# A change to a kernel

A Trainium2 kernel in Tile. Each change is traced through the code before it is run; then its result is given, and at the end why.

## The inputs

From the reference program:

~~~python
kernel_name = 'mk_macaron_d1_jaxref_r4_a65c74'
~~~

The reference program's inputs, by name, type and shape:

~~~text
L0_attn_x: float32 [8, 1024, 256]
L0_attn_gamma_h: float32 [256]
L0_attn_wq_h: float32 [256, 512]
L0_attn_wkv_h: float32 [256, 1024]
L0_attn_wo_h: float32 [512, 256]
L0_attn_ln_g: float32 [256]
L0_attn_ln_b: float32 [256]
L0_attn_wqkv_l: float32 [256, 1536]
L0_attn_wo_l: float32 [512, 256]
L0_attn_rt_q: float32 [256]
L0_attn_rt_kv: float32 [256]
L0_ffn_router_w: float32 [256, 8]
L0_ffn_router_b: float32 [8]
L0_ffn_W1: float32 [8, 256, 128]
L0_ffn_b1: float32 [8, 128]
L0_ffn_W2: float32 [8, 128, 256]
L0_ffn_b2: float32 [8, 256]
~~~

## The kernel

This version passes the check below. Lines that stand in the diff are not repeated here, as marked.

~~~python
# ... lines 1 to 3 stand in the diff
from concourse import mybir
from concourse.bass import ts
from concourse.masks import make_identity
# ... lines 7 to 16 stand in the diff
KD = D // P
E, FE = 8, 128
H, DH, W = 8, 64, 64
INNER = H * DH
KI = INNER // P
NSEL = 256
HALF = 512
NPAD = N + 2 * W
# ... lines 25 to 30 stand in the diff
    tc: tile.TileContext,
    x: bass.AP,
    gamma_h: bass.AP,
    wq_h: bass.AP,
    wkv_h: bass.AP,
    wo_h: bass.AP,
    ln_g: bass.AP,
    ln_b: bass.AP,
    wqkv_l: bass.AP,
    wo_l: bass.AP,
    rt: bass.AP,
    router_w: bass.AP,
    router_b: bass.AP,
    w1: bass.AP,
    b1: bass.AP,
    w2: bass.AP,
    b2: bass.AP,
    out: bass.AP,
# ... lines 49 to 100 stand in the diff
    nc.gpsimd.affine_select(
        out=later,
        in_=later,
        compare_op=ALU.is_gt,
        fill=0.0,
        base=0,
# ... lines 107 to 133 stand in the diff
    def evict(dst, src):
        flip[0] ^= 1
        if flip[0]:
            nc.vector.tensor_copy(dst, src)
        else:
# ... lines 139 to 144 stand in the diff
        ve = two.tile([P, NT], F32, tag="ve", name=f"ve_{n}")
        rstd = two.tile([P, NT], F32, tag="rstd", name=f"rstd_{n}")
        for t in range(NT):
            nc.vector.bn_stats(st[:, t, :], src[:, t, :])
            nc.vector.bn_aggr(mv[:, t, :], st[:, t, :])
        nc.vector.tensor_scalar_add(ve, mv[:, :, 1], EPS)
        nc.gpsimd.tensor_tensor(rstd, ve, mhalf, op=ALU.pow)
        return mv, rstd
    def normalise(dst, src, mv, rstd, t):
# ... lines 154 to 287 stand in the diff
            for j in range(2):
                if mask is not None:
                    nc.tensor.matmul(
                        sim[:, j, :, :], half, mask, start=True, stop=False
                    )
                r = slice(j * DH, (j + 1) * DH)
                for c in range(2):
                    nc.tensor.matmul(
                        sim[:, j, c, :],
                        qT[r, 2 * g + c, q0 : q0 + P],
                        kT[r, 2 * g + c, k0 : k0 + 2 * P],
                        start=(mask is None),
                        stop=(mask is None or c == 1),
                    )
            nmax = three.tile([P, 4], F32, tag="nmax", name=f"nmax_{n}_{g}")
            nc.vector.tensor_reduce(
                nmax.rearrange("p (c j) -> p c j", c=2),
                sim.rearrange("p j c k -> p c j k"),
                axis=AX.X,
                op=ALU.max,
                negate=True,
            )
            a = two.tile([P, 4, 2 * P], F32, tag="a", name=f"a_{n}_{g}")
            asum = three.tile([P, 4], F32, tag="asum", name=f"asum_{n}_{g}")
# ... lines 312 to 318 stand in the diff
                        bias=nmax[:, i : i + 1],
                        accum_out=asum[:, i : i + 1],
                    )
            nc.vector.reciprocal(asum, asum)
            aT = []
            for kc in range(2):
                pa = bank(f"pa_{n}_{g}_{kc}")
                for i in range(4):
                    nc.tensor.transpose(pa[:, ts(i, P)], a[:, i, ts(kc, P)], ident)
                at = two.tile([P, 4, P], F32, tag=f"at{kc}", name=f"at_{n}_{g}_{kc}")
                evict(at.rearrange("p i q -> p (i q)"), pa)
                aT.append(at)
            for i in range(4):
                hh = slice((4 * g + i) * DH, (4 * g + i + 1) * DH)
                for kc in range(2):
                    nc.tensor.matmul(
                        pav[:, hh],
                        aT[kc][:, i, :],
                        v(kc)[:, hh],
                        start=(kc == 0),
                        stop=(kc == 1),
                    )
            quad = slice(4 * g * DH, 4 * (g + 1) * DH)
            nc.vector.tensor_tensor(
                lo[:, quad].rearrange("p (i d) -> p i d", d=DH),
                pav[:, quad].rearrange("p (i d) -> p i d", d=DH),
                asum.unsqueeze(2).to_broadcast([P, 4, DH]),
                op=ALU.mult,
            )
# ... lines 348 to 361 stand in the diff
                    1.0,
                    rt_sb[:, r, :],
                    op0=ALU.mult,
                    op1=ALU.mult,
                    accum_out=sc[:, r, t : t + 1],
                )
        n2 = two.tile([P, NT], F32, tag="n2", name=f"n2_{n}")
        nc.vector.tensor_tensor(n2, mv[:, :, 0], mv[:, :, 0], op=ALU.mult)
        nc.vector.tensor_tensor(n2, n2, mv[:, :, 1], op=ALU.add)
        nc.vector.tensor_scalar(n2, n2, float(D), 1e-24, op0=ALU.mult, op1=ALU.max)
        rn = two.tile([P, NT], F32, tag="rn", name=f"rn_{n}")
        nc.gpsimd.tensor_tensor(rn, n2, mhalf, op=ALU.pow)
        for t in range(NT):
            nc.vector.tensor_scalar_mul(x1[:, t, :], x1[:, t, :], rn[:, t : t + 1])
        rbuf = big.tile([P, BIG], F32, tag="big", name=f"rbuf_{n}")
        for r in range(2):
            for hf in range(2):
                pr = bank(f"pr_{n}_{r}_{hf}")
                for i in range(4):
                    t = 4 * hf + i
                    nc.tensor.matmul(
                        pr[:, ts(i, P)],
                        sc[:, r, t : t + 1].to_broadcast([P, P]),
                        ident,
                        start=True,
                        stop=True,
                    )
                evict(rbuf[:, r * N + hf * HALF : r * N + (hf + 1) * HALF], pr)
        above = two.tile([P, 2, NT], F32, tag="above", name=f"above_{n}")
        tied = two.tile([P, 2, NT], F32, tag="tied", name=f"tied_{n}")
        for r in (1, 0):
            row = rbuf[:, r * N : (r + 1) * N]
            for t in range(NT):
                s = sc[:, r, t : t + 1]
                j1 = two.tile([P, N], BF16, tag="cmp", name=f"cmp1_{n}_{r}_{t}")
                nc.vector.tensor_scalar(
                    j1,
                    row,
                    s,
                    0.0,
                    op0=ALU.is_gt,
                    op1=ALU.add,
                    accum_out=above[:, r, t : t + 1],
                )
                j2 = two.tile([P, N], BF16, tag="cmp", name=f"cmp2_{n}_{r}_{t}")
                nc.vector.scalar_tensor_tensor(
                    j2[:, t * P :],
                    row[:, t * P :],
                    s,
                    later[:, : N - t * P],
                    op0=ALU.is_equal,
                    op1=ALU.mult,
                    accum_out=tied[:, r, t : t + 1],
                )
        rank = two.tile([P, 2, NT], F32, tag="rank", name=f"rank_{n}")
        nc.vector.tensor_tensor(rank, above, tied, op=ALU.add)
        hbuf = big.tile([P, BIG], F32, tag="big", name=f"hbuf_{n}")
        zT = hbuf[:, :1024].rearrange("p (r k c) -> p r k c", r=2, k=KD)
        hqT = hbuf[:, 1024:2048].rearrange("p (c q) -> p c q", c=KI)
        hkT = hbuf[:, 2048:3072].rearrange("p (c q) -> p c q", c=KI)
        hv = hbuf[:, 3072:4096].rearrange("p (c i) -> p c i", c=2)
        hot = {}
        for r in (1, 0):
            hot[r] = rbuf[:, r * 2048 : (r + 1) * 2048].rearrange("p (t j) -> p t j", t=NT)
            for t in range(NT):
                nc.vector.tensor_scalar(
                    hot[r][:, t, :], iota_s, rank[:, r, t : t + 1], None, op0=ALU.is_equal
                )
            for k in range(KD):
                pz = bank(f"pz_{n}_{r}_{k}")
                for t in range(NT):
                    nc.tensor.matmul(
                        pz[:, :NSEL],
                        x1[:, t, ts(k, P)],
                        hot[r][:, t, :],
                        start=(t == 0),
                        stop=(t == NT - 1),
                    )
                nc.vector.tensor_scalar_mul(
                    zT[:, r, k, :], pz[:, :NSEL], gam16[:, k : k + 1]
                )
        hotT = one.tile([P, 2, N], F32, tag="hotT", name=f"hotT_{n}")
        for jc in range(2):
            for hf in range(2):
                pp = bank(f"pp_{n}_{jc}_{hf}")
                for i in range(4):
                    nc.tensor.transpose(
                        pp[:, ts(i, P)], hot[0][:, 4 * hf + i, ts(jc, P)], ident
                    )
                evict(hotT[:, jc, ts(hf, HALF)], pp)
        for c in range(KI):
            pq = bank(f"pq_{n}_{c}")
            for k in range(KD):
                nc.tensor.matmul(
                    pq[:, :NSEL],
                    wq_sb[:, k, ts(c, P)],
                    zT[:, 0, k, :],
                    start=(k == 0),
                    stop=(k == KD - 1),
                )
            nc.scalar.mul(hqT[:, c, :], pq[:, :NSEL], DH**-0.5)
            pk = bank(f"pk_{n}_{c}")
            for k in range(KD):
                nc.tensor.matmul(
                    pk[:, :NSEL],
                    wkv_sb[:, k, ts(c, P)],
                    zT[:, 1, k, :],
                    start=(k == 0),
                    stop=(k == KD - 1),
                )
            nc.vector.tensor_copy(hkT[:, c, :], pk[:, :NSEL])
        for jc in range(2):
            pv = bank(f"pv_{n}_{jc}")
            for k in range(KD):
                nc.tensor.matmul(
                    pv,
                    zT[:, 1, k, ts(jc, P)],
                    wkv_sb[:, k, INNER:],
                    start=(k == 0),
                    stop=(k == KD - 1),
                )
            evict(hv[:, jc, :], pv)
        ho = one.tile([P, 2, D], F32, tag="ho", name=f"ho_{n}")
        for qt in range(2):
            loT = attend(
                hqT, qt * P, hkT, 0, lambda kc: hv[:, kc, :], None, f"{n}h{qt}"
            )
            pho = bank(f"pho_{n}_{qt}")
            for c in range(KI):
                nc.tensor.matmul(
                    pho[:, :D],
                    loT[:, c, :],
                    woh_sb[:, c, :],
                    start=(c == 0),
                    stop=(c == KI - 1),
# ... lines 497 to 509 stand in the diff
        ho, hotT = heavy(x1, mv, n)
        v = big.tile([P, BIG], F32, tag="big", name=f"v_{n}")
        v = v.rearrange("p (s i) -> p s i", i=INNER)
        kT = big.tile([P, BIG], F32, tag="big", name=f"kT_{n}")
        kT = kT.rearrange("p (c m) -> p c m", c=KI)
        qT = big.tile([P, BIG], F32, tag="big", name=f"qT_{n}")
        qT = qT[:, : KI * N].rearrange("p (c m) -> p c m", c=KI)
        for s in range(NT + 1):
            pv = bank(f"lv_{n}_{s}")
            for k in range(KD):
                nc.tensor.matmul(
                    pv,
                    xT[:, k, ts(s, P)],
                    wqkv_sb[:, k, 2 * INNER :],
                    start=(k == 0),
                    stop=(k == KD - 1),
                )
            evict(v[:, s, :], pv)
        KC = NPAD // 3
        for c in range(KI):
            for m in range(3):
                pk = bank(f"lk_{n}_{c}_{m}")
                for k in range(KD):
                    nc.tensor.matmul(
                        pk[:, :KC],
                        wqkv_sb[:, k, INNER + c * P : INNER + (c + 1) * P],
                        xT[:, k, ts(m, KC)],
                        start=(k == 0),
                        stop=(k == KD - 1),
                    )
                evict(kT[:, c, ts(m, KC)], pk[:, :KC])
            for hf in range(2):
                pq = bank(f"lq_{n}_{c}_{hf}")
                for k in range(KD):
                    nc.tensor.matmul(
                        pq,
                        wqkv_sb[:, k, ts(c, P)],
                        xT[:, k, W + hf * HALF : W + (hf + 1) * HALF],
                        start=(k == 0),
# ... lines 549 to 554 stand in the diff
                qT,
                t * P,
# ... lines 557 to 563 stand in the diff
            for c in range(KI):
                nc.tensor.matmul(
                    po[:, :D], loT[:, c, :], wol_sb[:, c, :], start=(c == 0), stop=False
                )
            for jc in range(2):
                nc.tensor.matmul(
                    po[:, :D],
                    hotT[:, jc, ts(t, P)],
                    ho[:, jc, :],
# ... lines 573 to 589 stand in the diff
    from concourse.bass_utils import run_bass_kernel_spmd
    def rows(a):
        a = np.asarray(a)
        return a.reshape(-1, P, a.shape[-1]).transpose(1, 0, 2)
    def column(a):
        return np.asarray(a).reshape(-1, P).T
    at = {k[len("L0_attn_") :]: v for k, v in inputs.items() if k.startswith("L0_attn_")}
    ff = {k[len("L0_ffn_") :]: v for k, v in inputs.items() if k.startswith("L0_ffn_")}
    given = {
        "x": at["x"],
        "gamma_h": column(at["gamma_h"]),
        "wq_h": rows(at["wq_h"]),
        "wkv_h": rows(at["wkv_h"]),
        "wo_h": rows(at["wo_h"]),
        "ln_g": column(at["ln_g"]),
        "ln_b": column(at["ln_b"]),
        "wqkv_l": rows(at["wqkv_l"]),
        "wo_l": rows(at["wo_l"]),
        "rt": np.stack([np.asarray(at["rt_q"]), np.asarray(at["rt_kv"])]),
        "router_w": rows(ff["router_w"]),
        "router_b": ff["router_b"],
        "w1": np.asarray(ff["W1"]).reshape(E, KD, P, FE).transpose(2, 1, 0, 3),
        "b1": np.asarray(ff["b1"]).T,
        "w2": np.asarray(ff["W2"]).transpose(1, 0, 2),
        "b2": ff["b2"],
    }
    nc = bacc.Bacc("TRN2", target_bir_lowering=False, num_devices=1)
    arrays, args = {}, []
    for name, a in given.items():
        a = np.ascontiguousarray(a)
        arrays[f"in_{name}"] = a
        args.append(
            nc.dram_tensor(f"in_{name}", a.shape, mybir.dt.from_np(a.dtype), kind="ExternalInput").ap()
        )
    args.append(nc.dram_tensor("out_x", (B, N, D), F32, kind="ExternalOutput").ap())
    with tile.TileContext(nc) as tc:
        macaron(tc, *args)
    r = run_bass_kernel_spmd(nc, [arrays], core_ids=[0])
    return r.results[0]["out_x"]
~~~

## The check

Each version is built for the chip and then run in the instruction-level simulator with its race detector on. The run must end, and the outputs must be finite and agree with the reference within bounds. A version can fail by a data race, a semaphore race, a deadlock, NaN or inf, wrong values, a read of memory that it has not written, or a refusal by the build. The simulator fills memory that was never written with NaN and refuses most reads of bytes that still belong to an earlier tile. Tile gives a tile its slot at its first write; tiles of one tag take their slots in the order in which the code first writes them, while other ready work may be reordered; a deadlock over slots is found when the kernel is built.

## Change 1, to the kernel above

~~~diff
--- before.py
+++ after.py
@@ -1,3 +1,4 @@
+import math
 from contextlib import ExitStack
 import concourse.bass as bass
 import concourse.tile as tile
@@ -7,10 +8,15 @@
 from concourse._compat import with_exitstack
 F32 = mybir.dt.float32
 BF16 = mybir.dt.bfloat16
+I32 = mybir.dt.int32
 AF = mybir.ActivationFunctionType
 ALU = mybir.AluOpType
 AX = mybir.AxisListType
 PSUM = bass.MemoryType.PSUM
+DRAM = bass.MemoryType.DRAM
+SP = mybir.EngineType.SP
+SYNC = mybir.DependencyInfo(mybir.DependencyClass.Sync, mybir.DependencyReason.DATA)
+ISSUE = mybir.DependencyInfo(mybir.DependencyClass.NoSync, mybir.DependencyReason.DATA)
 P = 128
 B, N, D = 8, 1024, 256
 NT = N // P
@@ -25,6 +31,10 @@
 BIG = 4608
 EPS = 1e-5
 MASKED = -(2.0**100)
+G = 2
+GT = G * NT
+NS = 40
+WROW = KD * FE + D + 1
 @with_exitstack
 def macaron(
     ctx: ExitStack,
@@ -49,52 +59,57 @@
 ):
     nc = tc.nc
     cons = ctx.enter_context(tc.tile_pool(name="cons", bufs=1))
-    hpool = ctx.enter_context(tc.tile_pool(name="h", bufs=2))
+    rows = ctx.enter_context(tc.tile_pool(name="rows", bufs=2))
     big = ctx.enter_context(tc.tile_pool(name="big", bufs=3))
     one = ctx.enter_context(tc.tile_pool(name="one", bufs=1))
     two = ctx.enter_context(tc.tile_pool(name="two", bufs=2))
     three = ctx.enter_context(tc.tile_pool(name="three", bufs=3))
     psim = ctx.enter_context(tc.tile_pool(name="psim", bufs=2, space=PSUM))
     pmm = ctx.enter_context(tc.tile_pool(name="pmm", bufs=4, space=PSUM))
-    def load_h(b):
-        h = hpool.tile([P, NT, D], F32, tag="h", name=f"h{b}")
-        src = x[b].rearrange("(t p) d -> p t d", p=P)
-        for i in range(2):
-            nc.sync.dma_start(out=h[:, ts(i, NT // 2), :], in_=src[:, ts(i, NT // 2), :])
-        return h
-    h_next = load_h(0)
+    dram = ctx.enter_context(tc.tile_pool(name="dram", bufs=1, space=DRAM))
+    slots = ctx.enter_context(tc.tile_pool(name="slots", bufs=3, space=DRAM))
+    h_a = dram.tile([B, N, D], F32, tag="h_a", name="h_a")
+    h_b = dram.tile([B, N, D], F32, tag="h_b", name="h_b")
+    wpk = dram.tile([E, P, WROW], F32, tag="wpk", name="wpk")
+    by_slot = [dram.tile([NS * P, D], F32, tag=f"xs{i}", name=f"xs{i}") for i in range(2)]
+    def by_tile(src, b):
+        return src[b].rearrange("(t p) d -> p t d", p=P)
     def load(src, name):
         t = cons.tile(list(src.shape), F32, tag=name, name=name)
         nc.scalar.dma_start(out=t, in_=src)
         return t
     rw_sb = load(router_w, "rw_sb")
-    b1_sb = load(b1, "b1_sb")
-    b2_sb = load(b2, "b2_sb")
     rb_sb = cons.tile([P, E], F32, tag="rb_sb", name="rb_sb")
     nc.scalar.dma_start(out=rb_sb, in_=router_b.partition_broadcast(P))
-    w1_sb = load(w1, "w1_sb")
-    w2_sb = load(w2, "w2_sb")
-    rt_sb = cons.tile([P, 2, D], F32, tag="rt_sb", name="rt_sb")
-    nc.scalar.dma_start(out=rt_sb, in_=rt.partition_broadcast(P))
-    lng_sb = load(ln_g, "lng_sb")
-    lnb_sb = load(ln_b, "lnb_sb")
-    gam_sb = load(gamma_h, "gam_sb")
-    wq_sb = load(wq_h, "wq_sb")
-    wkv_sb = load(wkv_h, "wkv_sb")
-    woh_sb = load(wo_h, "woh_sb")
-    wqkv_sb = load(wqkv_l, "wqkv_sb")
-    wol_sb = load(wo_l, "wol_sb")
+    wpk_p = wpk.rearrange("e p c -> p e c")
+    for k in range(KD):
+        nc.scalar.dma_start(out=wpk_p[:, :, ts(k, FE)], in_=w1[:, k, :, :])
+    nc.scalar.dma_start(out=wpk_p[:, :, KD * FE : KD * FE + D], in_=w2)
+    with nc.allow_non_contiguous_dma(reason="one bias for each expert and feature"):
+        nc.scalar.dma_start(out=wpk_p[:, :, WROW - 1], in_=b1)
+    zero = two.tile([P, D], F32, tag="junk", name="zero")
+    nc.vector.memset(zero, 0.0)
+    for xs in by_slot:
+        nc.sync.dma_start(
+            out=xs.rearrange("(i p) d -> p i d", p=P),
+            in_=zero.unsqueeze(1).to_broadcast([P, NS, D]),
+        )
     ident = cons.tile([P, P], F32, tag="ident", name="ident")
     make_identity(nc, ident)
     mhalf = cons.tile([P, NT], F32, tag="mhalf", name="mhalf")
     nc.gpsimd.memset(mhalf, -0.5)
-    iota_s = cons.tile([P, NSEL], F32, tag="iota_s", name="iota_s")
-    nc.gpsimd.iota(
-        iota_s,
-        pattern=[[1, NSEL]],
+    econst = cons.tile([P, GT], F32, tag="econst", name="econst")
+    nc.gpsimd.memset(econst, math.e)
+    lower = cons.tile([P, E, E], F32, tag="lower", name="lower")
+    nc.gpsimd.memset(lower, 1.0)
+    nc.gpsimd.affine_select(
+        out=lower,
+        in_=lower,
+        compare_op=ALU.is_gt,
+        fill=0.0,
         base=0,
+        pattern=[[1, E], [-1, E]],
         channel_multiplier=0,
-        allow_small_or_imprecise_dtypes=True,
     )
     later = cons.tile([P, N], BF16, tag="later", name="later")
     nc.gpsimd.memset(later, 1.0)
@@ -107,27 +122,66 @@
         pattern=[[1, N]],
         channel_multiplier=-1,
     )
-    lower = cons.tile([P, E, E], F32, tag="lower", name="lower")
-    nc.gpsimd.memset(lower, 1.0)
-    nc.gpsimd.affine_select(
-        out=lower,
-        in_=lower,
-        compare_op=ALU.is_gt,
-        fill=0.0,
+    ones = cons.tile([P, P], F32, tag="ones", name="ones")
+    nc.gpsimd.memset(ones, 1.0)
+    ones_b = cons.tile([P, P], BF16, tag="ones_b", name="ones_b")
+    nc.gpsimd.memset(ones_b, 1.0)
+    first = cons.tile([P, NS], F32, tag="first", name="first")
+    nc.gpsimd.iota(
+        first,
+        pattern=[[P, NS]],
         base=0,
-        pattern=[[1, E], [-1, E]],
         channel_multiplier=0,
+        allow_small_or_imprecise_dtypes=True,
+    )
+    b2_sb = cons.tile([96, D], F32, tag="b2_sb", name="b2_sb")
+    nc.vector.memset(b2_sb, 0.0)
+    expert = cons.tile([96, 1], F32, tag="expert", name="expert")
+    nc.gpsimd.memset(expert, -1.0)
+    for i in range(3):
+        nc.scalar.dma_start(out=b2_sb[32 * i : 32 * i + E, :], in_=b2)
+        nc.gpsimd.iota(
+            expert[32 * i : 32 * i + 32, :],
+            pattern=[[0, 1]],
+            base=0,
+            channel_multiplier=1,
+            allow_small_or_imprecise_dtypes=True,
+        )
+    b2_part = cons.tile([96, D], BF16, tag="b2_part", name="b2_part")
+    b2_s = cons.tile([96, D], BF16, tag="b2_s", name="b2_s")
+    nc.vector.tensor_copy(b2_s, b2_sb)
+    for i in range(1, 3):
+        nc.vector.tensor_copy(b2_part, b2_sb)
+        nc.vector.tensor_tensor(b2_sb, b2_sb, b2_part, op=ALU.subtract)
+        nc.vector.tensor_copy(b2_s[32 * i : 32 * i + 32, :], b2_sb[32 * i : 32 * i + 32, :])
+    rt_sb = cons.tile([P, 2, D], F32, tag="rt_sb", name="rt_sb")
+    nc.scalar.dma_start(out=rt_sb, in_=rt.partition_broadcast(P))
+    lng_sb = load(ln_g, "lng_sb")
+    lnb_sb = load(ln_b, "lnb_sb")
+    gam_sb = load(gamma_h, "gam_sb")
+    wq_sb = load(wq_h, "wq_sb")
+    wkv_sb = load(wkv_h, "wkv_sb")
+    woh_sb = load(wo_h, "woh_sb")
+    wqkv_sb = load(wqkv_l, "wqkv_sb")
+    wol_sb = load(wo_l, "wol_sb")
+    iota_s = cons.tile([P, NSEL], F32, tag="iota_s", name="iota_s")
+    nc.gpsimd.iota(
+        iota_s,
+        pattern=[[1, NSEL]],
+        base=0,
+        channel_multiplier=0,
+        allow_small_or_imprecise_dtypes=True,
     )
     half = cons.tile([P, P], BF16, tag="half", name="half")
     nc.gpsimd.memset(half, 0.0)
     nc.gpsimd.memset(half[0:1, 0:W], 1.0)
     nc.gpsimd.memset(half[32:33, W : 2 * W], 1.0)
-    wmask = cons.tile([P, 3, 2, 4 * W], BF16, tag="wmask", name="wmask")
+    wmask = cons.tile([P, 3, 4 * W], BF16, tag="wmask", name="wmask")
     nc.gpsimd.memset(wmask, 0.0)
-    nc.gpsimd.memset(wmask[0:1, :, :, 3 * W :], MASKED)
-    nc.gpsimd.memset(wmask[0:1, 0, :, 0:W], MASKED)
-    nc.gpsimd.memset(wmask[32:33, :, :, 0:W], MASKED)
-    nc.gpsimd.memset(wmask[32:33, 2, :, 3 * W :], MASKED)
+    nc.gpsimd.memset(wmask[0:1, :, 3 * W :], MASKED)
+    nc.gpsimd.memset(wmask[0:1, 0, 0:W], MASKED)
+    nc.gpsimd.memset(wmask[32:33, :, 0:W], MASKED)
+    nc.gpsimd.memset(wmask[32:33, 2, 3 * W :], MASKED)
     gam16 = cons.tile([P, KD], F32, tag="gam16", name="gam16")
     nc.vector.tensor_scalar_mul(gam16, gam_sb, D**0.5)
     flip = [0]
@@ -139,6 +193,13 @@
             nc.scalar.copy(dst, src)
     def bank(name):
         return pmm.tile([P, HALF], F32, tag="mm", name=name)
+    last_of = {AF.Exp: None, AF.Gelu: None}
+    def activate(dst, src, func, **kw):
+        i = nc.scalar.activation(dst, src, func, **kw).ins
+        before = last_of[AF.Gelu if func == AF.Exp else AF.Exp]
+        if before is not None:
+            tc.add_manual_dep(i, before.name, ISSUE, reason="tables take turns")
+        last_of[func] = i
     def stats(src, n):
         st = two.tile([P, NT, 6], F32, tag="st", name=f"st_{n}")
         mv = two.tile([P, NT, 2], F32, tag="mv", name=f"mv_{n}")
@@ -154,134 +215,248 @@
         nc.vector.tensor_scalar(
             dst, src, mv[:, t, 0:1], rstd[:, t : t + 1], op0=ALU.subtract, op1=ALU.mult
         )
-    def normalised_T(src, mv, rstd, n, affine):
+    def logits(y, lg, s, n):
+        mv, rstd = stats(y, n)
+        pl = bank(f"pl_{n}")
+        for hf in range(2):
+            pt = [bank(f"pt_{n}_{hf}_{k}") for k in range(KD)]
+            for i in range(4):
+                t = 4 * hf + i
+                normalise(y[:, t, :], y[:, t, :], mv, rstd, t)
+                for k in range(KD):
+                    nc.tensor.transpose(pt[k][:, ts(i, P)], y[:, t, ts(k, P)], ident)
+            yT = one.tile([P, KD, HALF], F32, tag="yTf", name=f"yTf_{n}_{hf}")
+            for k in range(KD):
+                evict(yT[:, k, :], pt[k])
+            for i in range(4):
+                t = 4 * hf + i
+                for k in range(KD):
+                    nc.tensor.matmul(
+                        pl[:, ts(t, E)],
+                        yT[:, k, ts(i, P)],
+                        rw_sb[:, k, :],
+                        start=(k == 0),
+                        stop=(k == KD - 1),
+                    )
+        nc.vector.tensor_tensor(
+            lg[:, ts(s, NT), :],
+            pl[:, : NT * E].rearrange("p (t e) -> p t e", e=E),
+            rb_sb.unsqueeze(1).to_broadcast([P, NT, E]),
+            op=ALU.add,
+        )
+    def plan(lg, n):
+        rank = one.tile([P, GT, E], F32, tag="erank", name=f"erank_{n}")
+        for s in range(G):
+            ls = lg[:, ts(s, NT), :]
+            mine = ls.unsqueeze(3).to_broadcast([P, NT, E, E])
+            other = ls.unsqueeze(2).to_broadcast([P, NT, E, E])
+            gt = two.tile([P, NT, E, E], F32, tag="cmp", name=f"gt_{n}_{s}")
+            eq = two.tile([P, NT, E, E], F32, tag="cmp", name=f"eq_{n}_{s}")
+            nc.vector.tensor_tensor(gt, other, mine, op=ALU.is_gt)
+            nc.vector.tensor_tensor(eq, other, mine, op=ALU.is_equal)
+            nc.vector.tensor_tensor(
+                eq, eq, lower.unsqueeze(1).to_broadcast([P, NT, E, E]), op=ALU.mult
+            )
+            nc.vector.tensor_tensor(gt, gt, eq, op=ALU.add)
+            nc.vector.tensor_reduce(rank[:, ts(s, NT), :], gt, axis=AX.X, op=ALU.add)
+        chosen = one.tile([P, GT, E], BF16, tag="chosen", name=f"chosen_{n}")
+        nc.vector.tensor_scalar(chosen, rank, 2.0, None, op0=ALU.is_lt)
+        pc = bank(f"pc_{n}")
+        nc.tensor.matmul(
+            pc[:, :P], later[:, :P], chosen.rearrange("p t e -> p (t e)"), start=True, stop=True
+        )
+        nc.tensor.matmul(
+            pc[:, P : 2 * P], ones_b, chosen.rearrange("p t e -> p (t e)"), start=True, stop=True
+        )
+        cnt = one.tile([P, E, GT], F32, tag="cnt", name=f"cnt_{n}")
+        nc.vector.tensor_copy(cnt, pc[:, P : 2 * P].rearrange("p (t e) -> p e t", e=E))
+        upto = one.tile([P, E, GT], F32, tag="upto", name=f"upto_{n}")
+        nc.vector.tensor_tensor_scan(
+            upto.rearrange("p e t -> p (e t)"),
+            ones,
+            cnt.rearrange("p e t -> p (e t)"),
+            0.0,
+            op0=ALU.mult,
+            op1=ALU.add,
+        )
+        tot = one.tile([P, E], F32, tag="tot", name=f"tot_{n}")
+        nc.vector.tensor_reduce(tot, cnt, axis=AX.X, op=ALU.add)
+        pad_i = one.tile([P, E], I32, tag="pad_i", name=f"pad_i_{n}")
+        nc.vector.tensor_scalar_add(pad_i, tot, float(P - 1))
+        nc.vector.tensor_single_scalar(pad_i, pad_i, -P, op=ALU.bitwise_and)
+        pad = one.tile([P, E], F32, tag="pad", name=f"pad_{n}")
+        nc.vector.tensor_copy(pad, pad_i)
+        end = one.tile([P, E], F32, tag="end", name=f"end_{n}")
+        nc.vector.tensor_tensor_scan(end, ones[:, :E], pad, 0.0, op0=ALU.mult, op1=ALU.add)
+        off = one.tile([P, E], F32, tag="off", name=f"off_{n}")
+        nc.vector.tensor_tensor(off, end, pad, op=ALU.subtract)
+        nc.vector.tensor_tensor(off, off, tot, op=ALU.add)
+        nc.vector.tensor_tensor(off, off, upto[:, :, GT - 1], op=ALU.subtract)
+        nc.vector.tensor_tensor(upto, upto, cnt, op=ALU.subtract)
+        nc.vector.tensor_tensor(
+            upto, upto, off.unsqueeze(2).to_broadcast([P, E, GT]), op=ALU.add
+        )
+        slot = one.tile([P, GT, E], F32, tag="slot", name=f"slot_{n}")
+        nc.vector.tensor_tensor(
+            slot,
+            pc[:, :P].rearrange("p (t e) -> p t e", e=E),
+            upto.rearrange("p e t -> p t e"),
+            op=ALU.add,
+        )
+        at, best = [], None
+        for c in range(2):
+            mine = one.tile([P, GT, E], F32, tag="mine", name=f"mine_{n}_{c}")
+            nc.vector.tensor_scalar(mine, rank, float(c), None, op0=ALU.is_equal)
+            took = one.tile([P, GT, E], F32, tag="took", name=f"took_{n}_{c}")
+            nc.vector.tensor_tensor(took, mine, slot, op=ALU.mult)
+            at_f = one.tile([P, GT], F32, tag="at_f", name=f"at_f_{n}_{c}")
+            nc.vector.tensor_reduce(at_f, took, axis=AX.X, op=ALU.add)
+            at_i = three.tile([P, GT], I32, tag=f"at{c}_i", name=f"at{c}_i_{n}")
+            nc.vector.tensor_copy(at_i, at_f)
+            at.append(at_i)
+            nc.vector.tensor_tensor(took, mine, lg, op=ALU.mult)
+            l = one.tile([P, GT], F32, tag=f"best{c}", name=f"best{c}_{n}")
+            nc.vector.tensor_reduce(l, took, axis=AX.X, op=ALU.add)
+            best = l if c == 0 else (best, l)
+        e = one.tile([P, GT], F32, tag="gexp", name=f"gexp_{n}")
+        nc.vector.tensor_tensor(e, best[1], best[0], op=ALU.subtract)
+        ex = one.tile([P, GT], F32, tag="gex", name=f"gex_{n}")
+        nc.gpsimd.tensor_tensor(ex, econst, e, op=ALU.pow)
+        gate = [
+            three.tile([P, GT], F32, tag=f"gate{c}", name=f"gate{c}_{n}") for c in range(2)
+        ]
+        nc.vector.tensor_scalar(e, ex, 1.0, 2.0, op0=ALU.add, op1=ALU.mult)
+        nc.vector.reciprocal(gate[0], e)
+        nc.vector.tensor_tensor(gate[1], gate[0], ex, op=ALU.mult)
+        cmp = two.tile([P, NS, E], F32, tag="cmp", name=f"ends_{n}")
+        nc.vector.tensor_tensor(
+            cmp,
+            end.unsqueeze(1).to_broadcast([P, NS, E]),
+            first.unsqueeze(2).to_broadcast([P, NS, E]),
+            op=ALU.is_le,
+        )
+        te = one.tile([P, NS], F32, tag="te", name=f"te_{n}")
+        nc.vector.tensor_reduce(te, cmp, axis=AX.X, op=ALU.add)
+        nc.vector.tensor_scalar_min(te, te, float(E - 1))
+        te_i = two.tile([1, NS], I32, tag="te_i", name=f"te_i_{n}")
+        nc.vector.tensor_copy(te_i, te[0:1, :])
+        sel = two.tile([96, NS], BF16, tag="sel", name=f"sel_{n}")
+        nc.vector.tensor_scalar(sel, te[:96, :], expert, None, op0=ALU.is_equal)
+        return at, gate, te_i, sel
+    def route(ys, lg, xs, n):
+        at, gate, te_i, sel = plan(lg, n)
+        sent = []
+        for t in range(GT):
+            for c in range(2):
+                i = nc.gpsimd.indirect_dma_start(
+                    xs,
+                    bass.IndirectOffsetOnAxis(ap=at[c][:, t : t + 1], axis=0),
+                    ys[t // NT][:, t % NT, :],
+                    None,
+                    bounds_check=NS * P - 1,
+                ).ins
+                if sent:
+                    tc.declare_no_dep(i, group=f"sent_{n}", reason="no two tokens share a slot")
+                    tc.add_manual_dep(i, sent[0].name, ISSUE, reason="which waits for readers")
+                tc.add_to_no_dep_group(f"sent_{n}", i)
+                sent.append(i)
+        return at, gate, te_i, sel, xs, sent
+    def experts(routed, n):
+        _, _, te_i, sel, xs, sent = routed
+        ys = slots.tile([NS * P, D], F32, tag="ys", name=f"ys_{n}")
+        for j in range(NS // 2):
+            m = f"{n}_{j}"
+            xp = three.tile([P, 2, D], F32, tag="xp", name=f"xp_{m}")
+            rows = slice(2 * j * P, 2 * (j + 1) * P)
+            i = nc.sync.dma_start(out=xp, in_=xs[rows, :].rearrange("(i p) d -> p i d", p=P)).ins
+            for s in sent:
+                tc.add_manual_dep(i, s.name, SYNC, reason="all rows are in their slots")
+            wt = two.tile([P, 2, WROW], F32, tag="wt", name=f"wt_{m}")
+            for i in range(2):
+                v = nc.values_load(
+                    te_i[0:1, 2 * j + i : 2 * j + i + 1], engines=[SP], min_val=0, max_val=E - 1
+                )
+                nc.sync.dma_start(
+                    out=wt[:, i, :],
+                    in_=wpk[bass.ds(v, 1), :, :].rearrange("e p c -> (e p) c"),
+                )
+            pt = bank(f"pt_{m}")
+            for i in range(2):
+                for k in range(KD):
+                    nc.tensor.transpose(pt[:, ts(2 * i + k, P)], xp[:, i, ts(k, P)], ident)
+            xT = two.tile([P, 2, KD, P], F32, tag="xT", name=f"xT_{m}")
+            evict(xT.rearrange("p i k c -> p (i k c)"), pt)
+            ph = bank(f"ph_{m}")
+            act = two.tile([P, 2, P], F32, tag="act", name=f"act_{m}")
+            for i in range(2):
+                for k in range(KD):
+                    nc.tensor.matmul(
+                        ph[:, ts(i, P)],
+                        wt[:, i, ts(k, FE)],
+                        xT[:, i, k, :],
+                        start=(k == 0),
+                        stop=(k == KD - 1),
+                    )
+                activate(
+                    act[:, i, :], ph[:, ts(i, P)], AF.Gelu, bias=wt[:, i, WROW - 1 : WROW]
+                )
+            po = bank(f"po_{m}")
+            for i in range(2):
+                nc.tensor.matmul(
+                    po[:, ts(i, D)],
+                    sel[:, 2 * j + i : 2 * j + i + 1].to_broadcast([96, P]),
+                    b2_s,
+                    start=True,
+                    stop=False,
+                )
+                nc.tensor.matmul(
+                    po[:, ts(i, D)],
+                    act[:, i, :],
+                    wt[:, i, KD * FE : KD * FE + D],
+                    start=False,
+                    stop=True,
+                )
+            yp = two.tile([P, 2, D], F32, tag="yp", name=f"yp_{m}")
+            evict(yp.rearrange("p i d -> p (i d)"), po)
+            nc.sync.dma_start(out=ys[rows, :].rearrange("(i p) d -> p i d", p=P), in_=yp)
+        return ys
+    def combine(dst, routed, ys, s, t, n):
+        at, gate = routed[:2]
+        for c in range(2):
+            col = slice(s * NT + t, s * NT + t + 1)
+            got = two.tile([P, D], F32, tag=f"got{c}", name=f"got{c}_{n}_{t}")
+            nc.gpsimd.indirect_dma_start(
+                got,
+                None,
+                ys,
+                bass.IndirectOffsetOnAxis(ap=at[c][:, col], axis=0),
+                bounds_check=NS * P - 1,
+            )
+            nc.vector.scalar_tensor_tensor(
+                dst, got, gate[c][:, col], dst, op0=ALU.mult, op1=ALU.add
+            )
+    def normalised_T(src, mv, rstd, n):
         yT = one.tile([P, KD, NPAD], F32, tag="yT", name=f"yT_{n}")
         for hf in range(2):
             pt = [bank(f"pt_{n}_{hf}_{k}") for k in range(KD)]
             for i in range(4):
                 t = 4 * hf + i
-                y = three.tile([P, D], F32, tag="y", name=f"y_{n}_{t}")
+                y = two.tile([P, D], F32, tag="junk", name=f"y_{n}_{t}")
                 normalise(y, src[:, t, :], mv, rstd, t)
                 for k in range(KD):
                     nc.tensor.transpose(pt[k][:, ts(i, P)], y[:, ts(k, P)], ident)
             for k in range(KD):
-                dst = yT[:, k, W + hf * HALF : W + (hf + 1) * HALF]
-                if affine:
-                    nc.vector.tensor_scalar(
-                        dst,
-                        pt[k],
-                        lng_sb[:, k : k + 1],
-                        lnb_sb[:, k : k + 1],
-                        op0=ALU.mult,
-                        op1=ALU.add,
-                    )
-                else:
-                    evict(dst, pt[k])
+                nc.vector.tensor_scalar(
+                    yT[:, k, W + hf * HALF : W + (hf + 1) * HALF],
+                    pt[k],
+                    lng_sb[:, k : k + 1],
+                    lnb_sb[:, k : k + 1],
+                    op0=ALU.mult,
+                    op1=ALU.add,
+                )
         return yT
-    def gates(yT, n):
-        pl = bank(f"pl_{n}")
-        for t in range(NT):
-            for k in range(KD):
-                nc.tensor.matmul(
-                    pl[:, ts(t, E)],
-                    yT[:, k, W + t * P : W + (t + 1) * P],
-                    rw_sb[:, k, :],
-                    start=(k == 0),
-                    stop=(k == KD - 1),
-                )
-        lg = one.tile([P, NT, E], F32, tag="lg", name=f"lg_{n}")
-        nc.vector.tensor_tensor(
-            lg,
-            pl[:, : NT * E].rearrange("p (t e) -> p t e", e=E),
-            rb_sb.unsqueeze(1).to_broadcast([P, NT, E]),
-            op=ALU.add,
-        )
-        mine = lg.unsqueeze(3).to_broadcast([P, NT, E, E])
-        other = lg.unsqueeze(2).to_broadcast([P, NT, E, E])
-        gt = two.tile([P, NT, E, E], F32, tag="cmp", name=f"gt_{n}")
-        eq = two.tile([P, NT, E, E], F32, tag="cmp", name=f"eq_{n}")
-        nc.vector.tensor_tensor(gt, other, mine, op=ALU.is_gt)
-        nc.vector.tensor_tensor(eq, other, mine, op=ALU.is_equal)
-        nc.vector.tensor_tensor(
-            eq, eq, lower.unsqueeze(1).to_broadcast([P, NT, E, E]), op=ALU.mult
-        )
-        nc.vector.tensor_tensor(gt, gt, eq, op=ALU.add)
-        rank = one.tile([P, NT, E], F32, tag="erank", name=f"erank_{n}")
-        nc.vector.tensor_reduce(rank, gt, axis=AX.X, op=ALU.add)
-        top = one.tile([P, NT], F32, tag="top", name=f"top_{n}")
-        nc.vector.tensor_reduce(top, lg, axis=AX.X, op=ALU.max)
-        ex = one.tile([P, NT, E], F32, tag="ex", name=f"ex_{n}")
-        nc.vector.tensor_tensor(
-            ex, lg, top.unsqueeze(2).to_broadcast([P, NT, E]), op=ALU.subtract
-        )
-        nc.scalar.activation(ex, ex, AF.Exp)
-        nc.vector.scalar_tensor_tensor(
-            ex, rank, 2.0, ex, op0=ALU.is_lt, op1=ALU.mult
-        )
-        tot = one.tile([P, NT], F32, tag="tot", name=f"tot_{n}")
-        nc.vector.tensor_reduce(tot, ex, axis=AX.X, op=ALU.add)
-        nc.vector.reciprocal(tot, tot)
-        g = one.tile([P, NT, E], F32, tag="g", name=f"g_{n}")
-        nc.vector.tensor_tensor(
-            g, ex, tot.unsqueeze(2).to_broadcast([P, NT, E]), op=ALU.mult
-        )
-        return g
-    def ffn(h, n):
-        mv, rstd = stats(h, n)
-        yT = normalised_T(h, mv, rstd, n, False)
-        g = gates(yT, n)
-        gTs, rows = [], []
-        for hf in range(2):
-            pg = bank(f"pg_{n}_{hf}")
-            for i in range(4):
-                nc.tensor.matmul(
-                    pg[:E, ts(i, P)], g[:, 4 * hf + i, :], ident, start=True, stop=True
-                )
-            gT = two.tile([E, HALF], F32, tag="gT", name=f"gT_{n}_{hf}")
-            evict(gT, pg[:E, :])
-            row = two.tile([P, 2, HALF], F32, tag="row", name=f"row_{n}_{hf}")
-            for e in range(E):
-                c = 32 * (e % 4)
-                nc.sync.dma_start(out=row[c : c + 1, e // 4, :], in_=gT[e : e + 1, :])
-            gTs.append(gT)
-            rows.append(row)
-        for hf in range(2):
-            act = big.tile([P, BIG], F32, tag="big", name=f"act_{n}_{hf}")
-            act = act[:, : E * HALF].rearrange("p (e c) -> p e c", e=E)
-            for e in range(E):
-                gb = three.tile([P, HALF], F32, tag="gb", name=f"gb_{n}_{hf}_{e}")
-                c = 32 * (e % 4)
-                nc.gpsimd.partition_broadcast(gb, rows[hf][c : c + 1, e // 4, :])
-                ph = bank(f"ph_{n}_{hf}_{e}")
-                for k in range(KD):
-                    nc.tensor.matmul(
-                        ph,
-                        w1_sb[:, k, e, :],
-                        yT[:, k, W + hf * HALF : W + (hf + 1) * HALF],
-                        start=(k == 0),
-                        stop=(k == KD - 1),
-                    )
-                nc.scalar.activation(act[:, e, :], ph, AF.Gelu, bias=b1_sb[:, e : e + 1])
-                nc.vector.tensor_tensor(act[:, e, :], act[:, e, :], gb, op=ALU.mult)
-            for i in range(4):
-                t = 4 * hf + i
-                po = bank(f"po_{n}_{t}")
-                nc.tensor.matmul(
-                    po[:, :D], gTs[hf][:, ts(i, P)], b2_sb, start=True, stop=False
-                )
-                for e in range(E):
-                    nc.tensor.matmul(
-                        po[:, :D],
-                        act[:, e, ts(i, P)],
-                        w2_sb[:, e, :],
-                        start=False,
-                        stop=(e == E - 1),
-                    )
-                nc.vector.scalar_tensor_tensor(
-                    h[:, t, :], po[:, :D], 0.5, h[:, t, :], op0=ALU.mult, op1=ALU.add
-                )
     def attend(qT, q0, kT, k0, v, mask, n):
-        lo = two.tile([P, INNER], F32, tag="lo", name=f"lo_{n}")
+        lo = one.tile([P, INNER], F32, tag="lo", name=f"lo_{n}")
         pav = bank(f"pav_{n}")
         for g in range(2):
             sim = psim.tile([P, 2, 2, 2 * P], F32, tag="sim", name=f"sim_{n}_{g}")
@@ -312,7 +487,7 @@
             for c in range(2):
                 for j in range(2):
                     i = 2 * c + j
-                    nc.scalar.activation(
+                    activate(
                         a[:, i, :],
                         sim[:, j, c, :],
                         AF.Exp,
@@ -348,14 +523,14 @@
         plt = bank(f"plt_{n}")
         for c in range(KI):
             nc.tensor.transpose(plt[:, ts(c, P)], lo[:, ts(c, P)], ident)
-        loT = two.tile([P, KI, P], F32, tag="loT", name=f"loT_{n}")
+        loT = one.tile([P, KI, P], F32, tag="loT", name=f"loT_{n}")
         evict(loT.rearrange("p c q -> p (c q)"), plt)
         return loT
     def heavy(x1, mv, n):
         sc = two.tile([P, 2, NT], F32, tag="sc", name=f"sc_{n}")
         for t in range(NT):
             for r in range(2):
-                junk = three.tile([P, D], F32, tag="y", name=f"junk_{n}_{t}_{r}")
+                junk = two.tile([P, D], F32, tag="junk", name=f"junk_{n}_{t}_{r}")
                 nc.vector.scalar_tensor_tensor(
                     junk,
                     x1[:, t, :],
@@ -497,13 +672,18 @@
                 )
             evict(ho[:, qt, :], pho[:, :D])
         return ho, hotT
-    def attention(h, n):
-        mv, rstd = stats(h, f"{n}a")
+    def attention(routed, ys, s, b):
+        n = f"{b}at"
         x1 = one.tile([P, NT, D], F32, tag="x1", name=f"x1_{n}")
+        nc.sync.dma_start(out=x1, in_=by_tile(x, b))
         for t in range(NT):
-            normalise(x1[:, t, :], h[:, t, :], mv, rstd, t)
+            combine(x1[:, t, :], routed, ys, s, t, n)
+        nc.sync.dma_start(out=by_tile(h_a, b), in_=x1)
+        mv, rstd = stats(x1, f"{n}a")
+        for t in range(NT):
+            normalise(x1[:, t, :], x1[:, t, :], mv, rstd, t)
         mv, rstd = stats(x1, f"{n}b")
-        xT = normalised_T(x1, mv, rstd, f"{n}b", True)
+        xT = normalised_T(x1, mv, rstd, f"{n}b")
         for k in range(KD):
             nc.gpsimd.memset(xT[:, k, :W], 0.0)
             nc.gpsimd.memset(xT[:, k, W + N :], 0.0)
@@ -549,6 +729,7 @@
                         stop=(k == KD - 1),
                     )
                 nc.scalar.mul(qT[:, c, ts(hf, HALF)], pq, DH**-0.5)
+        y = rows.tile([P, NT, D], F32, tag="rows", name=f"rows_{n}")
         for t in range(NT):
             kind = 0 if t == 0 else 2 if t == NT - 1 else 1
             loT = attend(
@@ -557,7 +738,7 @@
                 kT,
                 t * P,
                 lambda kc: v[:, t + kc, :],
-                wmask[:, kind, :, :],
+                wmask[:, kind].unsqueeze(1).to_broadcast([P, 2, 4 * W]),
                 f"{n}l{t}",
             )
             po = bank(f"lo_{n}_{t}")
@@ -573,17 +754,51 @@
                     start=False,
                     stop=(jc == 1),
                 )
-            nc.vector.tensor_tensor(h[:, t, :], po[:, :D], h[:, t, :], op=ALU.add)
-    for b in range(B):
-        h = h_next
-        if b + 1 < B:
-            h_next = load_h(b + 1)
-        ffn(h, f"{b}f0")
-        attention(h, f"{b}at")
-        ffn(h, f"{b}f1")
-        dst = out[b].rearrange("(t p) d -> p t d", p=P)
-        for i in range(2):
-            nc.sync.dma_start(out=dst[:, ts(i, NT // 2), :], in_=h[:, ts(i, NT // 2), :])
+            ha = two.tile([P, D], F32, tag="ha", name=f"ha_{n}_{t}")
+            nc.sync.dma_start(out=ha, in_=by_tile(h_a, b)[:, t, :])
+            nc.vector.tensor_tensor(y[:, t, :], po[:, :D], ha, op=ALU.add)
+        nc.sync.dma_start(out=by_tile(h_b, b), in_=y)
+        return y
+    def first_rows(b):
+        y = rows.tile([P, NT, D], F32, tag="rows", name=f"rows_{b}")
+        nc.sync.dma_start(out=y, in_=by_tile(x, b))
+        return y
+    def last(routed, ys, s, b):
+        for t in range(NT):
+            o = two.tile([P, D], F32, tag="ha", name=f"o_{b}_{t}")
+            nc.sync.dma_start(out=o, in_=by_tile(h_b, b)[:, t, :])
+            combine(o, routed, ys, s, t, f"{b}o")
+            nc.sync.dma_start(out=by_tile(out, b)[:, t, :], in_=o)
+    first_routed, first_out, last_routed = {}, {}, {}
+    def R0(g):
+        lg = one.tile([P, GT, E], F32, tag="lg", name=f"lg_{g}a")
+        ys = [first_rows(g * G + s) for s in range(G)]
+        for s in range(G):
+            logits(ys[s], lg, s, f"{g * G + s}f0")
+        first_routed[g] = route(ys, lg, by_slot[0], f"{g}f0")
+    def E0(g):
+        first_out[g] = experts(first_routed[g], f"{g}f0")
+    def A(g):
+        lg = one.tile([P, GT, E], F32, tag="lg", name=f"lg_{g}b")
+        ys = []
+        for s in range(G):
+            ys.append(attention(first_routed[g], first_out[g], s, g * G + s))
+            logits(ys[s], lg, s, f"{g * G + s}f1")
+        last_routed[g] = route(ys, lg, by_slot[1], f"{g}f1")
+    def E1(g):
+        ys = experts(last_routed[g], f"{g}f1")
+        for s in range(G):
+            last(last_routed[g], ys, s, g * G + s)
+    NG = B // G
+    R0(0)
+    E0(0)
+    for g in range(NG):
+        if g + 1 < NG:
+            R0(g + 1)
+        A(g)
+        if g + 1 < NG:
+            E0(g + 1)
+        E1(g)
 def kernel(**inputs):
     import numpy as np
     import concourse.bacc as bacc
~~~

### Trace

1. Hunks in order.
- Imports and constants: `math`, `I32`, `DRAM`, `SP`, `SYNC`, `ISSUE`; `G = 2`, `GT = 16`, `NS = 40`, `WROW = KD*FE + D + 1`.
- Pools: `h` becomes `rows` (2 slots); DRAM pools `dram` (`h_a`, `h_b`, `wpk`, `xs0`, `xs1`) and `slots` (3); `wpk` is packed; `zero` (tag `junk`) clears both `xs`; new `econst`; `lower` moves.
- New `ones`, `ones_b`, `first`, `b2_sb` [96, D], `expert`, `b2_part`, `b2_s`; loads move; `wmask` loses a dim.
- `activate` adds NoSync edges between Exp and Gelu.
- `gates` and `ffn` give way to `logits`, `plan`, `route`, `experts`, `combine`; `lo` moves to `one`.
- `attend` uses `activate`; `loT` moves to `one`; `junk` moves to `two`.
- `attention` loads `x1`, combines, stores `h_a`, fills a `rows` tile, stores `h_b`; the mask is broadcast.
- The driver becomes `R0`, `E0`, `A`, `E1`.

2. Sizes. P = 128, KD = 2, NT = 8, WROW = 513, NG = 4. Do 40 slot tiles suffice? A group makes 2048 × 2 = 4096 choices. The padded total is at most 4096 + 8 × 127 = 5112, rounded down to 4992. The last row is below `bounds_check` 5119.

3. Slot arithmetic. `later` uses `is_gt`, `pattern=[[1, N]]`, `channel_multiplier=-1`, so it is 1 where column > partition. As lhsT it counts chosen partitions below the output partition. `upto - cnt` is the exclusive scan over (e, t). `off = end - pad + tot - upto[e, 15]` is the padded start minus all earlier experts' counts. For example, tot = 500, 600 gives pad 512, 640. For e = 1, off = 1152 − 640 + 600 − 1100 = 12, and t = 0 starts at 500 + 12 = 512. Slots are unique. `pad_i` holds exact integers, and `& -128` rounds as intended.

4. Tile owner. `te[j]` counts the e with `end[e] <= 128j`. In the example, j = 3 gives 0 and j = 4 gives 1. Tiles past the end clamp to 7. Their rows hold zeros or earlier groups' rows, all finite, and `combine` never gathers them.

5. Gates. `gate[0] = 1/(2(1+ex))` and `gate[1] = gate[0]*ex`. This is the top-2 softmax with the removed `0.5` folded in. Since `e <= 0`, `ex` is at most 1. The bias now lies inside `ys` and is scaled by the gate, which equals the old `gT @ b2`.

6. Bias split. `b2_sb` is memset before three DMAs. After i = 1, rows 32..63 of `b2_s` take the first residual; after i = 2, rows 64..95 take the second. `expert` is 0..31 per quadrant if iota counts channels from the slice start; the Trainium skill does not say. If it counts absolute partitions, only the hi part is selected. That leaves a bf16-sized bias error, not NaN.

7. PSUM groups. In `po`, i = 0 runs start then stop on columns 0..255 before i = 1 starts on 256..511. The Trainium skill, "PSUM — Partial Sum Buffer", states that a start clears bits, not data, so the finished half survives. `ph`, `pc` and `pl` likewise close each group before the next opens. In `logits`, `pl` plus two `pt` banks take 3 of the 4 `mm` slots. In `plan`, `pc` is held while no other bank is needed. Each vector operation reads one PSUM input. The mask broadcast keeps the shape [P, 2, 256].

8. Scatter into `xs`. Program order is R0(0), E0(0), R0(1), A(0), E0(1), E1(0), R0(2). `xs0` alternates writer and reader correctly, as does `xs1`.
- Read after write: each `xp` load takes `SYNC` on all 32 entries of `sent`.
- Write after read: can scatters 1..31 overtake the 20 loads of the previous `experts`, or the zero fill? `sent[0]` keeps its tracked dependencies, and the Trainium skill, "DMA: Bandwidth & Descriptors", states that the wait happens on the issuing sequencer before dispatch. The `ISSUE` edge places the others behind it on the GpSimd queue.
- `declare_no_dep` names only the group `sent_{n}`, whose rows are disjoint by step 3.
- Older scatters finished before those loads, through `SYNC`.

9. SBUF slot counts.
- `at*_i` and `gate*` have 3 slots. Writers are R0(0), R0(1), A(0), R0(2), A(1). The fourth needs the first free, and its last reader is `combine` in A(0), which is earlier. The fifth comes when R0(1) has just been read by A(1)'s combines and A(0) by E1(0).
- `te_i` and `sel` have 2 slots. A(0) writes the third after E0(0) has read the first. R0(2) follows E0(1) and E1(0). A(1) writes while only R0(2) is live.
- `rows` has 2 slots, and both are freed by each `route` before the next pair is written.
- `lg` has 1 slot and is consumed in `plan`.
No tile waits on a later instruction.

10. DRAM `ys`, `bufs=3`. Writers are E0(0), E0(1), E1(0), E0(2). E0(0) is last read in A(0), E1(0) in its `last`, and E0(1) in A(1), all before E0(2). All 20 trips write 256 rows each, which covers 5120 rows before any gather.

11. Register read. `values_load` on SP reads `te_i`, whose slot is rewritten two plans later. It is a traced read of a pool tile, and no printed line removes its edge. The index stays within 0..7. The three kinds of DMA cover `wpk` columns 0..255, 256..511 and 512.

12. First writers. `x1` and the `first_rows` tiles come from DMA. `h_a[b]` is stored before the in-place `normalise`, and that write waits for the store's read. `ha` reloads it, and `h_b[b]` is stored before `logits` normalises `y`. The removed `h` residual is thereby restored. `lo` and `loT` on one slot are read before the next `attend` writes them. The `activate` edges all point backward in program order.

13. SBUF, KiB per partition.
- `cons`: weights 4 + 8 + 4 + 12 + 4, `rt_sb` 2, `later` 2, `b2` tiles 2, `wmask` 1.5, `iota_s` 1, `ident` and `ones` 1, small tiles about 1.5; total 43.
- `rows` 16, `big` 54.
- `one`: `yT` 9, `x1` 8, `hotT` 8, `yTf` 4, `ho` 2, `lo` 2, `loT` 2, plan tiles about 5; total 40.
- `two`: `wt` 8.1, `a` 8, `at0/1` 8, `cmp` 4, `xT` 4, `yp` 4, `got0/1` 4, `act` 2, `junk` 2, `ha` 2, small about 2; total 48.
- `three`: `xp` 6 plus about 1.
The sum is about 208, against the roughly 208 usable that the Trainium skill, "SBUF — State Buffer", gives. In bytes with 32-byte padding: `cons` 43,520; `rows` 16,384; `big` 55,296; `one` 39,936; `two` 48,320; `three` 7,104. The total is 210,560, below 212,992 by 2,432. The margin is thin but positive.

14. Weighing. No printed line yields a certain fault. The open risks, by order met, are a build refusal (2.4 KiB of room, the int immediate, the broadcast operands), then a race report on the indirect scatters, then a value difference. The riskiest new access is the ungrouped-order scatter into `xs`, closed by the `ISSUE` edge to `sent[0]` and the `SYNC` edges on each `xp` load. The version is expected to pass.

Verdict before the run: it passes the check (chance of passing: 62 in 100).

### Result

The version passed the check. It also gave the right result on a Trainium2 chip.

## Why change 1 passed

A near version produced NaN or inf:

~~~text
NonfiniteError: xs_0f0_400 has 17664 nan elements, 26.953125%
~~~

From that version to this one:

~~~diff
--- before.py
+++ after.py
@@ -72,4 +72,5 @@
     h_b = dram.tile([B, N, D], F32, tag="h_b", name="h_b")
     wpk = dram.tile([E, P, WROW], F32, tag="wpk", name="wpk")
+    by_slot = [dram.tile([NS * P, D], F32, tag=f"xs{i}", name=f"xs{i}") for i in range(2)]
     def by_tile(src, b):
         return src[b].rearrange("(t p) d -> p t d", p=P)
@@ -87,4 +88,11 @@
     with nc.allow_non_contiguous_dma(reason="one bias for each expert and feature"):
         nc.scalar.dma_start(out=wpk_p[:, :, WROW - 1], in_=b1)
+    zero = two.tile([P, D], F32, tag="junk", name="zero")
+    nc.vector.memset(zero, 0.0)
+    for xs in by_slot:
+        nc.sync.dma_start(
+            out=xs.rearrange("(i p) d -> p i d", p=P),
+            in_=zero.unsqueeze(1).to_broadcast([P, NS, D]),
+        )
     ident = cons.tile([P, P], F32, tag="ident", name="ident")
     make_identity(nc, ident)
@@ -336,7 +344,6 @@
         nc.vector.tensor_scalar(sel, te[:96, :], expert, None, op0=ALU.is_equal)
         return at, gate, te_i, sel
-    def route(ys, lg, n):
+    def route(ys, lg, xs, n):
         at, gate, te_i, sel = plan(lg, n)
-        xs = slots.tile([NS * P, D], F32, tag="xs", name=f"xs_{n}")
         sent = []
         for t in range(GT):
@@ -351,4 +358,5 @@
                 if sent:
                     tc.declare_no_dep(i, group=f"sent_{n}", reason="no two tokens share a slot")
+                    tc.add_manual_dep(i, sent[0].name, ISSUE, reason="which waits for readers")
                 tc.add_to_no_dep_group(f"sent_{n}", i)
                 sent.append(i)
@@ -768,5 +776,5 @@
         for s in range(G):
             logits(ys[s], lg, s, f"{g * G + s}f0")
-        first_routed[g] = route(ys, lg, f"{g}f0")
+        first_routed[g] = route(ys, lg, by_slot[0], f"{g}f0")
     def E0(g):
         first_out[g] = experts(first_routed[g], f"{g}f0")
@@ -777,5 +785,5 @@
             ys.append(attention(first_routed[g], first_out[g], s, g * G + s))
             logits(ys[s], lg, s, f"{g * G + s}f1")
-        last_routed[g] = route(ys, lg, f"{g}f1")
+        last_routed[g] = route(ys, lg, by_slot[1], f"{g}f1")
     def E1(g):
         ys = experts(last_routed[g], f"{g}f1")
~~~

The weak place is the load in `experts`: `xs[rows, :]` reads all 5120 rows, 256 per trip, while `route` scatters only 2048 × 2 = 4096. The other 1024 rows get no token: the padding of each expert to a multiple of 128, and the tiles past the end.

In the near version `xs` was a fresh `slots.tile` for each `route`. The check fills never-written memory with NaN, and the message reports it: 17664 is 26.953125% of 65536 = 256 × 256 elements, the size of one `xp` load, with 17664 / 256 = 69 empty rows, likely an expert's padding.

The passing version keeps two lasting tiles, `by_slot`, and fills each from `zero` with `to_broadcast([P, NS, D])`, covering 40 × 128 rows. An unscattered row then holds zero or an earlier group's finite row. The rule, from the check and the code: every row loaded needs a writer under that name.

Reuse adds a write-after-read hazard. The `ISSUE` edge to `sent[0]` holds the later scatters behind the one that waits, as step 8 traced. Omitting the edge: not run.

The trace in hindsight. The forecast was right. Steps 4 and 8 decided it, but step 4 applied "zeros or earlier groups' rows" only to tiles past the end and skipped padding rows inside an expert's last tile.

Step 13 is false in four sums: "`cons` 43,520" is 43,776; "`one` 39,936" is 40,320; "`two` 48,320" is 48,960; "210,560, below 212,992 by 2,432" is 211,840, below about 212,800 by about 1,000. Step 14's "2.4 KiB of room" is about 1 KiB. Both counts assume 32-byte padding and weight shapes inferred from use.

Step 11 guessed that `values_load` is tracked. The result settles space, operand legality and the race check on the scatters; step 6's iota doubt stays open, as the bounds could hide it.

To carry over. When an indirect scatter fills a padded slot buffer that a later plain DMA loads whole, count the rows scattered against the rows loaded and find a writer for the padding rows under the same tile name. If the buffer is then reused across groups, check that every scatter freed from tracking is still ordered behind the previous readers.
